# A change to a kernel

A Trainium2 kernel in raw Bass. Each change is traced through the code before it is run; then its result is given, and at the end why.

## The inputs

The reference program's inputs, by name, type and shape:

~~~text
x: float32 [64, 64, 512]
itok_B_0_6: int32 [64]
itok_B_1_198: int32 [64]
cond_1: float32 [64, 1]
itok_B_0_7: int32 [64]
L0_cond_W: float32 [512, 512]
L0_cond_A: float32 [8, 16, 512]
L0_cond_Bm: float32 [8, 512, 16]
L0_cond_scalings: float32 [8]
L1_cond_weights: float32 [200, 64, 64]
L2_cond_Wq: float32 [512, 512]
L2_cond_Wk: float32 [512, 512]
L2_cond_Wv: float32 [512, 512]
L2_cond_Wo: float32 [512, 512]
L3_cond_weights: float32 [8, 64, 64]
~~~

## The kernel

This version passes the check below. Parts that the changes do not touch are left out, as marked.

~~~python
import math
from contextlib import ExitStack
import concourse.bass as bass
from concourse import mybir
F32 = mybir.dt.float32
F32R = mybir.dt.float32r
I32 = mybir.dt.int32
ALU = mybir.AluOpType
ACT = mybir.ActivationFunctionType
AX = mybir.AxisListType
P = 128
SEQS, S, D = 64, 64, 512
NC = D // P
TILES = 2
PT = TILES * P
PAIRS = SEQS * S // PT
PSEQ = PT // S
SEQT = P // S
HEADS, HD = 16, 32
JG = P // HD
HG = 2
ADAPTERS, RANK = 8, 16
MASKED = -1.0e30
BETA_MAX = 4.0
BANK = 512
NW = 5
W0, WQ, WK, WV, WO = range(NW)
OUT, MIX, SC = (0, 1), (2, 3), (4, 5, 6, 7)
X1T, Q, AT = SC[0:2], (OUT[0], MIX[0]), (OUT[1], MIX[1])
SQ = 32
BLOCKS = PT // SQ
DOWN = OUT[1]
def cond_resid_kernel(nc, x, idx0, idx1, cond, idx3, W, A, Bm, scal, w1, Wq, Wk, Wv, Wo, w3, out):
# ... lines 34 to 36 left out
    b_parts = nc.dram_tensor("b_parts", [2, ADAPTERS * RANK, D], F32, kind="Internal").ap()
    x1_rows = nc.dram_tensor("x1_rows", [PAIRS, TILES, P, D], F32, kind="Internal").ap()
    x1_blocks = x1_rows.rearrange("i t (h j) (g n) -> i g j (t h) n", j=SQ, g=JG)
    with ExitStack() as ctx:
        def sb(name, shape, dt=F32):
            return ctx.enter_context(nc.sbuf_tensor(name, shape, dt))
        def sem(name):
            return ctx.enter_context(nc.semaphore(name))
        ctx.enter_context(nc.allow_non_contiguous_dma(reason="a few small tables are loaded once"))
        ident = sb("ident", [P, P])
        still = sb("still", [P, P])
        own = sb("own", [P, S])
        mask = sb("mask", [P, S])
        block_mask = sb("block_mask", [P, P])
        idx0_row = sb("idx0_row", [1, SEQS], I32)
        scal_rows = sb("scal_rows", [P, 1])
        own_rows = sb("own_rows", [PSEQ * RANK, PSEQ])
        own_half = sb("own_half", [PSEQ * RANK, SEQT])
        idx1_row = sb("idx1_row", [1, SEQS], I32)
        idx3_row = sb("idx3_row", [1, SEQS], I32)
        scal_row = sb("scal_row", [1, ADAPTERS])
        cond_row = sb("cond_row", [1, SEQS])
        idx0_first = sb("idx0_first", [1, PSEQ])
        one_row = sb("one_row", [1, P])
        from_adapter = sb("from_adapter", [P, ADAPTERS])
        of_adapter = sb("of_adapter", [P, ADAPTERS])
        adapter_of = sb("adapter_of", [P, 1])
        adapter_from = sb("adapter_from", [P, 1])
        scal_of = sb("scal_of", [P, ADAPTERS])
        chosen = sb("chosen", [P, PSEQ])
        beta = sb("beta", [P, SEQS])
        w_hi = sb("w_hi", [P, NW, NC, D], F32R)
        w_lo = sb("w_lo", [P, NW, NC, D], F32R)
        a_all = sb("a_all", [P, NC, P])
        b_hi = sb("b_hi", [P, D], F32R)
        b_lo = sb("b_lo", [P, D], F32R)
        w_whole = sb("w_whole", [P, NC, NC, P])
        x_in = sb("x_in", [P, BLOCKS, P])
        xT = sb("xT", [P, NC, PT])
        xT_hi = sb("xT_hi", [P, NC, PT], F32R)
        xT_lo = sb("xT_lo", [P, NC, PT], F32R)
        a_sel = sb("a_sel", [P, NC, PSEQ * RANK])
        b_sel = sb("b_sel", [3 * SEQT * RANK, TILES, D], F32R)
        xa_low = sb("xa_low", [PSEQ * RANK, P])
        xa_sum = sb("xa_sum", [PSEQ * RANK, P])
        xa = sb("xa", [PSEQ * RANK, P])
        xa_hi = sb("xa_hi", [PSEQ * RANK, P], F32R)
        xa_parts = sb("xa_parts", [3 * SEQT * RANK, TILES, P], F32R)
        x0 = sb("x0", [P, TILES, D])
        x1_in = sb("x1_in", [P, BLOCKS, P])
        x1_first = x1_in[:].rearrange("p (t b) n -> p t (b n)", t=TILES)
        x1_kept = sb("x1_kept", [P, TILES, D])
        x1T = sb("x1T", [P, NC, PT])
        x1T_hi = sb("x1T_hi", [P, NC, PT], F32R)
        x1T_lo = sb("x1T_lo", [P, NC, PT], F32R)
        qkT = sb("qkT", [P, 2, NC, PT])
        qT = qkT[:, 0]
        kT = qkT[:, 1]
        v = sb("v", [P, TILES, D])
        probs = sb("probs", [P, HG, HEADS * S])
        row_max = sb("row_max", [P, HG, HEADS])
        row_sum = sb("row_sum", [P, HG, HEADS])
        row_inv = sb("row_inv", [P, HG, HEADS])
        probsT = sb("probsT", [P, HG, HEADS * S])
        attnT_hi = sb("attnT_hi", [P, NC, PT], F32R)
        attnT_lo = sb("attnT_lo", [P, NC, PT], F32R)
        x2_y = sb("x2_y", [P, 2, TILES, D])
        x2 = x2_y[:, 0]
        y = x2_y[:, 1]
        x_first = x2_y[:, 1]
        w1_in = sb("w1_in", [P, TILES, S])
        w3_in = sb("w3_in", [P, TILES, S])
        w1_own = sb("w1_own", [P, TILES, S])
        w3_own = sb("w3_own", [P, TILES, S])
        a_nat = v[:, 0, :]
        b_nat = v[:, 1, :].rearrange("p (c n) -> p c n", c=NC)
        b_in = x0[:, 0, :]
        xa_first = x2_y[:, 0, 0, 0:PT]
        xa_first_hi = attnT_hi[:, 0, :]
        xa_first_lo = attnT_lo[:, 0, :]
        def as_stage(ap, pattern):
            return ap.rearrange(pattern, d=D)
        stage = {W0: as_stage(probsT[:], "p t (c d) -> p (t c) d"),
                 WK: as_stage(probs[:], "p t (c d) -> p (t c) d"),
                 WQ: qkT[:].rearrange("p a c n -> p (a c n)").rearrange("p (c d) -> p c d", d=D),
                 WV: probsT[:].rearrange("p t n -> p (t n)").rearrange("p (b n) -> p b n", n=P),
                 WO: x2_y[:].rearrange("p a t d -> p (a t d)").rearrange("p (b n) -> p b n", n=P)}
        def diagonal(n):
            return bass.AP(tensor=probsT, offset=n, ap=[[HG * HEADS * S, P], [D + P, NC], [NC, P // NC]])
        banks = ctx.enter_context(nc.psum_tensor("banks", [P, 8 * BANK], F32))
        bank = [banks[:, b * BANK:(b + 1) * BANK] for b in range(8)]
        idx0_loaded = sem("idx0_loaded")
        cond_loaded = sem("cond_loaded")
        idx0_cast = sem("idx0_cast")
        rows_mm = sem("rows_mm")
        adapter_step = sem("adapter_step")
        scal_step = sem("scal_step")
        chosen_ready = sem("chosen_ready")
        first_lo_done = sem("first_lo_done")
        first_copied = sem("first_copied")
        xa_first_masked = sem("xa_first_masked")
        xa_first_hi_done = sem("xa_first_hi_done")
        xa_first_split = sem("xa_first_split")
        b_in_loaded = sem("b_in_loaded")
        a_loaded = sem("a_loaded")
# ... lines 142 to 215 left out
        y_copied_act = sem("y_copied_act")
        y_copied_dve = sem("y_copied_dve")
        w1_ready = sem("w1_ready")
        w3_ready = sem("w3_ready")
        GROUP_A, GROUP_B = 4, 5
        GROUPS_OF = {W0: range(0, 4), WK: range(6, 10), WQ: range(10, 14)}
        ring = [0, 6, 7, 4, 5, 6, 7, 4, 5, 6, 0, 7, 6, 7]
        XA_FIRST, ROWS = 0, 1
        GROUPS = len(ring)
        def bank_of_group(g):
            return bank[ring[g]]
        def heads(ap):
            return ap.rearrange("p (h k) -> p h k", k=S)
        def tok(t):
            return slice(t * P, (t + 1) * P)
        def half(b):
            return slice(b * 64, (b + 1) * 64)
        def key_columns(m, t, r):
            at = (m // 2 * TILES + t) * P + r * S
            return slice(at, at + S)
        def own_tokens(t, r):
            return slice(t * P + r * S, t * P + (r + 1) * S)
        def attn_of(ap, r):
            return ap.rearrange("p j (t b s) -> p b j t s", t=TILES, b=SEQT)[:, r]
        def attn_bank(r):
            return bank[AT[r]].rearrange("p (j t s) -> p j t s", j=NC, t=TILES)
        def own_blocks(r):
            by_half = x1_in[:].rearrange("p (b h) n -> p b (h n)", h=S // SQ)
            return by_half[:, 0:4:3, :] if r == 0 else by_half[:, 1:3, :]
        def every_fourth(ap, c):
            return ap.rearrange("q (p c) -> q c p", c=NC)[:, c, :]
        def in_rows_of_b(ap):
            return ap.rearrange("q (p c) -> q c p", c=NC)
        def in_chunks(ap):
            return ap.rearrange("p (c n) -> p c n", n=P)
        def after(i, n):
            return not isinstance(i, int) or 0 <= i + n < PAIRS
        def parted(i):
            return isinstance(i, int)
        def out_banks(i):
            return OUT if after(i, 1) else MIX
        def y_banks(i):
            if not isinstance(i, int):
                return Q
            return SC[0:2] if after(i, 2) else OUT
        def last_attn(ap, t, r):
            return ap.rearrange("p j (t b s) -> p j t b s", t=TILES, b=SEQT)[:, :, t, r]
        def last_attn_bank(t, r):
            return bank[SC[TILES * t + r]][:, 0:PT].rearrange("p (j s) -> p j s", j=NC)
        HALF_D = D // 2
        PARTS_V, PARTS_O = range(NC), range(NC, 2 * NC)
        def matrix_part(w, n):
            k = WV if n in PARTS_V else WO
            return w[:, k, :, n % NC * P:(n % NC + 1) * P]
        def whole_part(n):
            return w_whole[:, n % NC]
        block = ctx.enter_context(nc.Block())
        LAST_ALIKE = PAIRS - 4
        def in_steps(engine, step):
            step(0)
            with engine.Fori(1, LAST_ALIKE + 1) as i:
                step(i)
            for i in range(LAST_ALIKE + 1, PAIRS):
                step(i)
        def load_blocks(queue, k, matrix):
            for g in range(JG):
                queue.dma_start(stage[k][g * SQ:(g + 1) * SQ],
                                matrix.rearrange("(b j) (g n) -> g j b n", j=SQ, g=JG)[g]).then_inc(w_loaded[k], 16)
        @block.sync
        def _(sp):
            sp.sem_inc(y_stored, 1)
            def pair_indices(row, rows, i):
                return [sp.value_load(row[0:1, bass.ds(i * PSEQ + n, 1)], min_val=0, max_val=rows - 1)
                        for n in range(PSEQ)]
            def gather(dst, table, at, arrived, moved, which=range(PSEQ)):
                for n in which:
                    t, b = divmod(n, SEQT)
                    sp.dma_start(dst[half(b ^ t if moved else b), t, :],
                                 table[bass.ds(at[n], 1), :, :].rearrange("a c e -> (a c) e")).then_inc(arrived, 16)
            def gather_b(at):
                for n in range(PSEQ):
                    t, b = divmod(n, SEQT)
                    for k, part in enumerate((0, 0, 1)):
                        row = (k * SEQT + b) * RANK
                        sp.dma_start(b_sel[row:row + RANK, t, :].bitcast(F32),
                                     b_parts[part, bass.ds(at[n] * RANK, RANK), :]).then_inc(b_loaded, 16)
            def load_x(i):
                for g in range(JG):
                    sp.dma_start(x_in[g * SQ:(g + 1) * SQ], x_blocks[i, g] if isinstance(i, int)
                                 else x_blocks[bass.ds(i, 1), g].rearrange("a j b n -> (a j) b n"))\
                        .then_inc(x_loaded, 16)
            def one_pair(ap, i, pattern):
                return ap[i] if isinstance(i, int) else ap[bass.ds(i, 1)].rearrange(pattern)
            def store_first_x1():
                sp.wait_ge(x1_first_copied_act, 1)
                sp.wait_ge(x1_first_copied_dve, 1)
                for g in range(JG):
                    rows = slice(g * SQ, (g + 1) * SQ)
                    sp.dma_start(x1_rows[0, :, rows, :].rearrange("t p d -> p t d"), x1_first[rows]).then_inc(x1_stored, 16)
            def store_x1(i):
                sp.wait_ge(x1_copied, SEQT * i)
                for g in range(JG):
                    sp.dma_start(x1_blocks[i, g] if isinstance(i, int)
                                 else x1_blocks[bass.ds(i, 1), g].rearrange("a j b n -> (a j) b n"),
                                 x1_in[g * SQ:(g + 1) * SQ]).then_inc(x1_stored, 16)
            def load_x1_rows(i):
                if after(i, -1):
                    sp.wait_ge(x2_added, TILES * i)
                else:
                    sp.wait_ge(x1_stored, 16 * JG)
                sp.dma_start(x1_kept[:], one_pair(x1_rows, i, "a t p d -> (a t) p d").rearrange("t p d -> p t d"))\
                    .then_inc(x1_kept_loaded, 16)
            def store_y(i):
                sp.wait_ge(y_copied_act, i + 1)
                sp.wait_ge(y_copied_dve, i + 1)
                sp.dma_start(out_v[i] if isinstance(i, int)
                             else out_v[bass.ds(i, 1)].rearrange("a p t d -> (a p) t d"), y).then_inc(y_stored, 16)
            sp.dma_start(idx0_row[:], idx0.rearrange("(a n) -> a n", a=1)).then_inc(idx0_loaded, 16)
            sp.dma_start(scal_row[:], scal.rearrange("(a n) -> a n", a=1)).then_inc(scal_loaded, 16)
            sp.dma_start(cond_row[:], cond.rearrange("n a -> a n")).then_inc(cond_loaded, 16)
            sp.dma_start(idx1_row[:], idx1.rearrange("(a n) -> a n", a=1)).then_inc(w1_loaded, 16)
            sp.dma_start(idx3_row[:], idx3.rearrange("(a n) -> a n", a=1)).then_inc(w3_loaded, 16)
            sp.wait_ge(w1_loaded, 16)
            gather(w1_in, w1, pair_indices(idx1_row, w1.shape[0], 0), w1_loaded, False)
            sp.wait_ge(turned, NC)
            load_blocks(sp, WV, Wv)
            sp.wait_ge(idx0_loaded, 16)
            adapters_of_pair1 = pair_indices(idx0_row, ADAPTERS, 1)
            load_x(1)
            sp.wait_ge(turned_lo, GROUP_B + 1)
            for part, b_part in enumerate((b_hi, b_lo)):
                sp.dma_start(b_parts[part], b_part[:].bitcast(F32)).then_inc(b_parts_stored, 16)
            sp.wait_ge(w3_loaded, 16)
            gather(w3_in, w3, pair_indices(idx3_row, w3.shape[0], 0), w3_loaded, True)
            sp.wait_ge(b_parts_stored, 16 * 2)
            gather_b(adapters_of_pair1)
            def gather_w1(i):
                at = pair_indices(idx1_row, w1.shape[0], i)
                sp.wait_ge(w1_ready, i)
                gather(w1_in, w1, at, w1_loaded, False)
            def turned_in(i):
                sp.wait_ge(x_turned, i - 1)
                load_x(i)
            def gather_own_b(i):
                at = pair_indices(idx0_row, ADAPTERS, i)
                sp.wait_ge(x0_mm, TILES * i)
                gather_b(at)
            gather_w1(1)
            turned_in(2)
            store_first_x1()
            gather_w1(2)
            def step(i):
                if after(i, 3):
                    turned_in(i + 3)
                if after(i, 2):
                    gather_own_b(i + 2)
                if after(i, 1):
                    store_x1(i + 1)
                if after(i, 3):
                    gather_w1(i + 3)
                load_x1_rows(i)
                if after(i, -1):
                    store_y(i - 1)
                if after(i, 1):
                    at3 = pair_indices(idx3_row, w3.shape[0], i + 1)
                    sp.wait_ge(w3_ready, i + 1)
                    gather(w3_in, w3, at3, w3_loaded, True, range(PSEQ - 1))
                    sp.wait_ge(x1_stored, 16 * JG * (i + 2))
                    gather(w3_in, w3, at3, w3_loaded, True, range(PSEQ - 1, PSEQ))
            in_steps(sp, step)
            for t in range(TILES):
                sp.wait_ge(y_copied_act, PAIRS + t)
                if t == 1:
                    sp.wait_ge(y_copied_dve, PAIRS)
                sp.dma_start(out_v[PAIRS - 1][:, t, :], y[:, t, :]).then_inc(y_stored, 16)
            sp.wait_ge(y_stored, 1 + 16 * (PAIRS + 1))
        @block.tensor
        def _(pe):
            def turn(g, pieces, ordered=None):
                earlier = [n for n in range(g) if ring[n] == ring[g]]
                if earlier:
                    pe.wait_ge(turned_lo, earlier[-1] + 1)
                to = in_chunks(bank_of_group(g)) if ordered is None else ordered(bank_of_group(g))
                turn_pieces(g, to, pieces, range(NC))
            def turn_pieces(g, to, pieces, which):
                for c in which:
                    last = nc.tensor.transpose(to[:, c, :], pieces[c], ident[:])
                if which[-1] == NC - 1:
                    last.then_inc(turned, 1)
            def pieces_of(k, dc):
                return [every_fourth(stage[k][:, oc, :], dc) for oc in range(NC)]
            def turn_part(k, dc):
                if dc == 0:
                    if k != W0:
                        pe.wait_ge(w_loaded[k], 16)
                if k == W0:
                    pe.wait_ge(diag_added, dc + 1)
                turn(GROUPS_OF[k][dc], pieces_of(k, dc))
            def stay_busy(n):
                for _ in range(n):
                    nc.tensor.matmul(bank[MIX[0]][:, 0:P], still[:], still[:], start=True, stop=True)
            def turn_first_x():
                pe.wait_ge(x_first_loaded, 16)
                for t in range(TILES):
                    for c in range(NC):
                        last = nc.tensor.transpose(bank[SC[t]][:, c * P:(c + 1) * P],
                                                   every_fourth(x_first[:, t, :], c), ident[:])
                    last.then_inc(xT_mm, 1)
            def spread_rows():
                pe.wait_ge(idx0_cast, 1)
                pe.wait_ge(scal_loaded, 16)
                pe.wait_ge(cond_loaded, 16)
                at = 0
# ... lines 429 to 433 left out
            def first_adapters_down():
                pe.wait_ge(turned_lo, GROUP_A + 1)
                pe.wait_ge(first_copied, TILES)
                for c in range(NC):
                    last = nc.tensor.matmul(bank[XA_FIRST][:, 0:PT], a_all[:, c, :], xT[:, c, :],
                                            start=(c == 0), stop=(c == NC - 1))
                last.then_inc(xa_mm, 1)
# ... lines 441 to 460 left out
            def layer0_part(t, c):
                nc.tensor.matmul(bank[MIX[t]][:], xT_hi[:, c, tok(t)], w_hi[:, W0, c, :],
                                 start=(c == 0), stop=False)
                nc.tensor.matmul(bank[MIX[t]][:], xT_hi[:, c, tok(t)], w_lo[:, W0, c, :],
                                 start=False, stop=False)
                nc.tensor.matmul(bank[MIX[t]][:], xT_lo[:, c, tok(t)], w_hi[:, W0, c, :],
                                 start=False, stop=False)
            def layer0(i):
                pe.wait_ge(xT_split, i)
                for t in range(TILES):
                    for c in range(NC):
                        layer0_part(t, c)
                    adapters_up(i, t)
            def adapters_up(i, t):
                if t == 0:
                    pe.wait_ge(b_loaded, 16 * 3 * PSEQ * i)
                    pe.wait_ge(xa_hi_placed, i)
                    pe.wait_ge(xa_lo_placed, i)
                nc.tensor.matmul(bank[MIX[t]][:], xa_parts[:, t, :], b_sel[:, t, :],
                                 start=False, stop=True).then_inc(x0_mm, 1)
            def mix(rows_of, w_own, out_banks, done):
                for t in range(TILES):
                    for r in range(SEQT):
                        nc.tensor.matmul(bank[out_banks[t]][half(r ^ t), :], w_own[half(r), t, :],
                                         rows_of[half(r), t, :], start=True, stop=True).then_inc(done, 1)
            def layer1_ready(i):
                pe.wait_ge(w1_ready, i + 1)
                pe.wait_ge(x0_copied_act, i + 1)
                pe.wait_ge(x0_copied_dve, i + 1)
            def first_layer1():
                mix(x0, w1_own, MIX, x1_first_mm)
# ... lines 492 to 501 left out
            def turn_first_x1(t):
                for c in range(NC):
                    last = nc.tensor.transpose(bank[X1T[t]][:, c * P:(c + 1) * P], every_fourth(x1_first[:, t, :], c),
                                               ident[:])
                last.then_inc(x1T_mm, 1)
            def project_T(w, out_banks, m, split=None):
                out_ap = bank[out_banks[m // 2]][:, (m % 2) * PT:(m % 2 + 1) * PT]
                cols = slice(m * P, (m + 1) * P)
                for c in range(NC):
# ... lines 511 to 514 left out
                for c in range(NC):
                    last = nc.tensor.matmul(out_ap, w_hi[:, w, c, cols], x1T_lo[:, c, :], start=False,
                                            stop=(c == NC - 1))
                return last
            def key_part(i, m):
                last = project_T(WK, MIX, m, split=TILES * (i + 1) if m == 0 else None)
                if m % 2 == 1:
                    last.then_inc(k_mm, 1)
            def query_part(m, split=None):
                last = project_T(WQ, Q, m, split)
                if m % 2 == 1:
                    last.then_inc(q_mm, 1)
            def values(i, t, x0_of=None):
                if t == 1:
                    if after(i, -1):
                        pe.wait_ge(attn_split, SEQT * i)
                    else:
                        pe.wait_ge(xa_summed, 1)
                for c in range(NC):
                    if x0_of is not None and c == NC - 1:
                        layer1_ready(x0_of)
                    nc.tensor.matmul(bank[OUT[t]][:], x1T_hi[:, c, tok(t)], w_hi[:, WV, c, :],
                                     start=(c == 0), stop=False)
                    nc.tensor.matmul(bank[OUT[t]][:], x1T_hi[:, c, tok(t)], w_lo[:, WV, c, :],
                                     start=False, stop=False)
                    last = nc.tensor.matmul(bank[OUT[t]][:], x1T_lo[:, c, tok(t)], w_hi[:, WV, c, :],
                                            start=False, stop=(c == NC - 1))
                last.then_inc(v_mm, 1)
            def scores(i):
                for mm, k_copied in enumerate((k_copied_act, k_copied_dve)):
                    pe.wait_ge(k_copied, i + 1)
                    pe.wait_ge(q_scaled, 2 * i + mm + 1)
                    for t in range(TILES):
                        for r in range(SEQT):
                            for h in range(2):
                                for j in range(JG):
                                    m, rows = 2 * mm + h, slice(j * HD, (j + 1) * HD)
                                    if not parted(i) and (mm, t, r, h, j) == (1, TILES - 1, SEQT - 1, 1, JG - 1):
                                        pe.wait_ge(y_copied_act, i - 1)
                                        pe.wait_ge(y_copied_dve, i - 1)
                                    last = nc.tensor.matmul(bank[SC[j]][half(h), key_columns(m, t, r)],
                                                            qT[rows, m, own_tokens(t, r)],
                                                            kT[rows, m, own_tokens(t, r)], start=True, stop=True)
                last.then_inc(s_mm, 1)
            def turn_probs(i, g, pieces):
                for at in pieces:
                    n, c = divmod(at, NC)
                    last = nc.tensor.transpose(bank[SC[2 * g + n]][:, c * P:(c + 1) * P],
                                               probs[:, g, at * P:(at + 1) * P], ident[:])
                    if at % NC == NC - 1:
                        last.then_inc(pT_mm, 1)
            def pT_copied(i, groups):
                pe.wait_ge(pT_copied_act, HG * i + groups)
                pe.wait_ge(pT_copied_dve, HG * i + groups)
            def attend():
                for t in range(TILES):
                    for j in range(JG):
                        for r in range(SEQT):
                            for m in range(NC):
                                at = j % 2 * BANK + (m // 2 * TILES + t) * P + m % 2 * S
                                head = (JG * m + j) * HD
                                last = nc.tensor.matmul(
                                    attn_bank(r)[m * HD:(m + 1) * HD, j, t, :], v[half(r), t, head:head + HD],
                                    probsT[half(r), j // 2, at:at + S], start=True, stop=True)
                last.then_inc(av_mm, 1)
            def attend_last():
                for t in range(TILES):
                    for j in range(JG):
                        for r in range(SEQT):
                            for m in range(NC):
                                at = j % 2 * BANK + (m // 2 * TILES + t) * P + m % 2 * S
                                head = (JG * m + j) * HD
                                last = nc.tensor.matmul(
                                    last_attn_bank(t, r)[m * HD:(m + 1) * HD, j, :], v[half(r), t, head:head + HD],
                                    probsT[half(r), j // 2, at:at + S], start=True, stop=True)
                    last.then_inc(av_mm, 1)
            def layer2_out(i, t):
                if after(i, 1):
                    pe.wait_ge(v_copied, TILES * (i + 1) + t + 1)
                    if t == 0:
                        pe.wait_ge(attn_hi_done, SEQT * (i + 1))
                else:
                    pe.wait_ge(attn_hi_done, SEQT * i + t + 1)
                    pe.wait_ge(last_hi_done, t + 1)
                if t == 1 and after(i, 3):
                    pe.wait_ge(xa_summed, i + 3)
                at = bank[out_banks(i)[t]]
                for c in range(NC):
                    nc.tensor.matmul(at[:], attnT_hi[:, c, tok(t)], w_hi[:, WO, c, :], start=(c == 0), stop=False)
                    nc.tensor.matmul(at[:], attnT_hi[:, c, tok(t)], w_lo[:, WO, c, :], start=False, stop=False)
                if not after(i, 1):
                    pe.wait_ge(attn_split, SEQT * (i + t + 1))
                elif t == 0:
                    pe.wait_ge(attn_split, SEQT * (i + 1))
                for c in range(NC):
                    last = nc.tensor.matmul(at[:], attnT_lo[:, c, tok(t)], w_hi[:, WO, c, :],
                                            start=False, stop=(c == NC - 1))
                last.then_inc(x2_mm, 1)
            def layer3_ready(i):
                pe.wait_ge(w3_ready, i + 1)
                pe.wait_ge(x2_added, TILES * (i + 1))
            def layer3(i):
                mix(x2, w3_own, y_banks(i), y_mm)
            def step(i):
                prev, nxt, nxt2 = after(i, -1), after(i, 1), after(i, 2)
                if not prev:
                    pe.wait_ge(part_split, len(PARTS_V))
                values(i, 0)
                if prev:
                    values(i, 1)
                if not nxt:
                    last_step(i)
                    return
                layer0(i + 1)
                if not prev:
                    values(i, 1, x0_of=i + 1)
                    layer1()
                pe.wait_ge(probs_done[0], i + 1)
                turn_probs(i, 0, range(7))
                turn_probs(i, 0, range(7, 8))
                if prev and not nxt2:
                    pe.wait_ge(probs_done[1], i + 1)
                    turn_probs(i, 1, range(7))
                    layer1_ready(i + 1)
                    turn_probs(i, 1, range(7, 8))
                if prev:
                    if nxt2:
                        pe.wait_ge(v_copied, TILES * (i + 1))
                        adapters_down(i + 2, x0_of=i + 1)
                    layer1()
                    for t in range(TILES):
                        layer2_out(i - 1, t)
                if nxt2:
                    pe.wait_ge(probs_done[1], i + 1)
                    turn_probs(i, 1, range(8))
                if not prev:
                    pe.wait_ge(v_copied, TILES)
                    adapters_down(2)
                pe.wait_ge(x1_hi_done, TILES * (i + 2))
                if not prev:
                    query_part(0, split=TILES * 2)
                pe.wait_ge(x1_copied, SEQT * i + 1)
                for m in range(NC):
                    if m == 2:
                        pe.wait_ge(x1_copied, SEQT * (i + 1))
                    key_part(i + 1, m)
                for m in range(NC) if prev else range(1, NC):
                    if m == 2:
                        pe.wait_ge(k_copied_act, i + 2)
                    if prev and m == (1 if parted(i) else 3):
                        pe.wait_ge(k_copied_dve, i + 2)
                        pT_copied(i, HG)
                        layer3_ready(i - 1)
                    query_part(m)
                    if m == (1 if parted(i) else 3):
                        if not prev:
                            pe.wait_ge(k_copied_dve, 2)
                            pT_copied(0, HG)
                            pe.wait_ge(xa_summed, 2)
                        elif parted(i):
                            layer3(i - 1)
                        attend()
                        if not parted(i):
                            pe.wait_ge(q_scaled, 2 * i + 4)
                            pe.sem_inc(queries_scaled, 1)
                            layer3(i - 1)
                if not prev:
                    pe.wait_ge(part_split, len(PARTS_V) + len(PARTS_O))
                elif parted(i):
                    pe.wait_ge(y_copied_act, i)
                    pe.wait_ge(y_copied_dve, i)
                scores(i + 1)
            def last_step(i):
                for t in range(TILES):
                    layer2_out(i - 1, t)
                pe.wait_ge(probs_done[0], i + 1)
                turn_probs(i, 0, range(8))
                pe.wait_ge(probs_done[1], i + 1)
                turn_probs(i, 1, range(8))
                layer3_ready(i - 1)
                layer3(i - 1)
                pT_copied(i, HG)
                attend_last()
            pe.wait_ge(still_set, 1)
            stay_busy(8)
            pe.wait_ge(ident_step, 2)
            turn_first_x()
            pe.wait_ge(consts_step, 13)
            spread_rows()
            stay_busy(3)
            for c in range(NC):
                if c == NC - 1:
                    pe.wait_ge(first_copied, TILES)
                turn_part(W0, c)
            pe.wait_ge(a_loaded, 16)
            turn(GROUP_A, [every_fourth(a_nat, c) for c in range(NC)])
            for c in range(NC):
                pe.wait_ge(turned_lo, GROUPS_OF[W0][c] + 1)
                for t in range(TILES):
                    layer0_part(t, c)
                if c == 0:
                    pe.wait_ge(b_ordered, 1)
                    turn(GROUP_B, [b_nat[:, n, :] for n in range(NC)], in_rows_of_b)
                    first_adapters_down()
                else:
                    turn_part(WK, c - 1)
            first_adapters_up()
            turn_part(WK, 3)
            pe.wait_ge(w_loaded[WQ], 16)
            first_q = GROUPS_OF[WQ][0]
# ... lines 725 to 748 left out
            for t in range(TILES):
                layer2_out(PAIRS - 1, t)
            pe.wait_ge(w3_ready, PAIRS)
            pe.wait_ge(x2_added, TILES * (PAIRS - 1) + 1)
            for r in range(SEQT):
                nc.tensor.matmul(bank[MIX[0]][half(r), :], w3_own[half(r), 0, :], x2[half(r), 0, :],
                                 start=True, stop=True).then_inc(y_mm, 1)
            pe.wait_ge(x2_added, TILES * PAIRS)
            pe.wait_ge(y_copied_act, PAIRS - 1)
            for n, to in enumerate((MIX[1], OUT[0])):
                for r in range(SEQT):
# ... lines 760 to 763 left out
        def _(act):
            def copy(dst, src):
                return nc.scalar.activation(dst, src, ACT.Copy)
            def load_w(k, matrix):
                act.dma_start(stage[k], matrix.rearrange("(c p) d -> p c d", p=P)).then_inc(w_loaded[k], 16)
# ... lines 769 to 773 left out
            def take_hi(g, dst, src=None):
                act.wait_ge(turned, g + 1)
                copy(dst, bank_of_group(g) if src is None else src).then_inc(turned_hi, 1)
            def x_hi(i):
                act.wait_ge(x_turned, i)
                if not (isinstance(i, int) and i == 1):
                    act.wait_ge(x0_mm, TILES * i)
                copy(xT_hi[:], xT[:]).then_inc(xT_hi_done, 1)
            def select_a(i):
                if not (isinstance(i, int) and i == 0):
                    act.wait_ge(xa_mm, i)
                for n in range(PSEQ):
                    at = act.value_load(idx0_row[0:1, bass.ds(i * PSEQ + n, 1)], min_val=0, max_val=ADAPTERS - 1)
                    last = copy(a_sel[:, :, n * RANK:(n + 1) * RANK], a_all[:, :, bass.ds(at * RANK, RANK)])
                last.then_inc(a_ready, 1)
            def xa_low_part(i):
                act.wait_ge(xa_mm, i + 1)
                copy(xa_low[:], bank[DOWN][half(1), 0:P]).then_inc(xa_low_done, 1)
# ... lines 792 to 802 left out
            def x0_copy(i):
                act.wait_ge(x0_mm, TILES * i + 1)
                copy(x0[:, 0, :], bank[MIX[0]]).then_inc(x0_copied_act, 1)
            def first_x1_copy():
                act.wait_ge(x1_first_mm, SEQT)
                copy(x1_first[:, 0, :], bank[MIX[0]]).then_inc(x1_first_copied_act, 1)
            def first_x1T_hi():
                for t in range(TILES):
                    act.wait_ge(x1T_mm, t + 1)
                    copy(x1T_hi[:, :, tok(t)], in_chunks(bank[X1T[t]])).then_inc(x1_hi_done, 1)
            def x1_copy(i):
                act.wait_ge(x1_stored, 16 * JG * i)
                act.wait_ge(x1_turned, PSEQ * i)
                for r in range(SEQT):
                    copy(own_blocks(r), bank[MIX[r]].rearrange("p (t n) -> p t n", t=TILES))\
                        .then_inc(x1_copied, 1)
            def x1T_hi_part(i):
                act.wait_ge(v_mm, TILES * i)
                for t in range(TILES):
                    act.wait_ge(x1_turned, PSEQ * (i - 1) + SEQT * (t + 1))
                    copy(x1T_hi[:, :, tok(t)], x1T[:, :, tok(t)]).then_inc(x1_hi_done, 1)
            def copy_k(i):
                act.wait_ge(k_mm, 2 * i + 1)
                copy(kT[:, 0:2, :], bank[MIX[0]].rearrange("p (m n) -> p m n", n=PT)).then_inc(k_copied_act, 1)
            def copy_v(i, t):
                act.wait_ge(v_mm, TILES * i + t + 1)
                copy(v[:, t, :], bank[OUT[t]]).then_inc(v_copied, 1)
            def exp(i, g):
                act.wait_ge(s_less_max, HG * i + g + 1)
                nc.scalar.activation(probs[:, g, :], probs[:, g, :], ACT.Exp).then_inc(exp_done, 1)
            def copy_pT(i, g):
                act.wait_ge(pT_mm, 2 * (HG * i + g) + 2)
                copy(probsT[:, g, BANK:2 * BANK], bank[SC[2 * g + 1]]).then_inc(pT_copied_act, 1)
            def copy_y(i):
                act.wait_ge(y_stored, 1 + 16 * i)
                act.wait_ge(y_mm, TILES * SEQT * i + SEQT)
                copy(y[:, 0, :], bank[y_banks(i)[0]]).then_inc(y_copied_act, 1)
            def step(i):
                prev, nxt, nxt2 = after(i, -1), after(i, 1), after(i, 2)
                if nxt2:
                    select_a(i + 2)
                copy_v(i, 0)
                exp(i, 0)
                if prev:
                    copy_v(i, 1)
                else:
                    x0_copy(1)
                exp(i, 1)
                if not nxt:
                    last_step(i)
                    return
                if prev:
                    x0_copy(i + 1)
                    copy_pT(i, 0)
# ... lines 857 to 874 left out
                if nxt2:
                    x_hi(i + 2)
                if prev:
                    copy_k(i + 1)
                if prev and parted(i):
                    copy_y(i - 1)
                act.wait_ge(av_mm, i + 1)
                for r in range(SEQT):
                    copy(attn_of(attnT_hi[:], r), attn_bank(r)).then_inc(attn_hi_done, 1)
                if not parted(i):
                    copy_y(i - 1)
            def last_step(i):
                for g in range(HG):
                    copy_pT(i, g)
                copy_y(i - 1)
                for t in range(TILES):
                    act.wait_ge(av_mm, i + t + 1)
                    copy(last_attn(attnT_hi[:], t, 0), last_attn_bank(t, 0)).then_inc(attn_hi_done, 1)
            def part_hi(n):
                act.wait_ge(part_turned, n + 1)
                copy(matrix_part(w_hi, n), whole_part(n)).then_inc(part_hi_done, 1)
            def take_matrix(k):
                for c, g in enumerate(GROUPS_OF[k]):
                    take_hi(g, w_hi[:, k, c, :])
# ... lines 899 to 937 left out
            in_steps(act, step)
            act.wait_ge(y_stored, 1 + 16 * (PAIRS - 1))
            act.wait_ge(y_mm, TILES * SEQT * (PAIRS - 1) + SEQT)
            copy(y[:, 0, :], bank[MIX[0]]).then_inc(y_copied_act, 1)
            act.wait_ge(y_mm, TILES * SEQT * (PAIRS - 1) + 3 * SEQT)
            copy(y[:, 1, HALF_D:D], bank[OUT[0]][:, 0:HALF_D]).then_inc(y_copied_act, 1)
        @block.vector
        def _(dve):
            def copy(dst, src):
                return nc.vector.tensor_copy(dst, src)
            def rest(dst, whole, hi):
                return nc.vector.tensor_tensor(dst, whole, hi.bitcast(F32), ALU.subtract)
            def take_lo(g, dst, hi, src=None):
                dve.wait_ge(turned_hi, g + 1)
                rest(dst, bank_of_group(g) if src is None else src, hi).then_inc(turned_lo, 1)
            def turn_x(i):
                dve.wait_ge(x_loaded, 16 * JG * i)
                dve.wait_ge(xa_mm, i)
                if not (isinstance(i, int) and i == 1):
                    dve.wait_ge(xT_split, i - 1)
                nc.vector.transpose(xT[:].rearrange("p c (b j) -> p b c j", j=SQ),
                                    x_in[:].rearrange("p b (e c) -> p b c e", c=NC)).then_inc(x_turned, 1)
            def x_lo(i):
                dve.wait_ge(xT_hi_done, i)
                rest(xT_lo[:], xT[:], xT_hi[:]).then_inc(xT_split, 1)
            def sum_xa(i):
                dve.wait_ge(xa_low_done, i)
                nc.vector.tensor_tensor(xa_sum[:], bank[DOWN][half(0), 0:P], xa_low[:], ALU.add)\
                    .then_inc(xa_summed, 1)
            def scale_xa(i):
                dve.wait_ge(xa_summed, i)
                nc.vector.tensor_tensor(
                    xa[:].rearrange("p (b s) -> p b s", s=S), xa_sum[:].rearrange("p (b s) -> p b s", s=S),
                    own_half[:].unsqueeze(2).to_broadcast([PSEQ * RANK, SEQT, S]), ALU.mult).then_inc(xa_scaled, 1)
# ... lines 972 to 980 left out
            def x0_copy(i):
                dve.wait_ge(x0_mm, TILES * (i + 1))
                copy(x0[:, 1, :], bank[MIX[1]]).then_inc(x0_copied_dve, 1)
            def first_x1_copy():
                dve.wait_ge(x1_first_mm, TILES * SEQT)
                copy(x1_first[:, 1, :], bank[MIX[1]]).then_inc(x1_first_copied_dve, 1)
            def first_x1T_lo():
                for t in range(TILES):
                    dve.wait_ge(x1_hi_done, t + 1)
                    rest(x1T_lo[:, :, tok(t)], in_chunks(bank[X1T[t]]), x1T_hi[:, :, tok(t)]).then_inc(x1_split, 1)
            def turn_x1(i):
# ... lines 992 to 994 left out
                for t in range(TILES):
                    for r in range(SEQT):
                        nc.vector.transpose(
                            x1T[:, :, own_tokens(t, r ^ t)].rearrange("p c (b j) -> p b c j", j=SQ),
                            bank[MIX[r]][:, t * PT:(t + 1) * PT].rearrange("p (b e c) -> p b c e", b=S // SQ, c=NC))\
                            .then_inc(x1_turned, 1)
            def x1T_lo_part(i):
                dve.wait_ge(x1_hi_done, TILES * (i + 1))
                rest(x1T_lo[:], x1T[:], x1T_hi[:]).then_inc(x1_split, TILES)
            def copy_k(i):
                dve.wait_ge(k_mm, 2 * (i + 1))
                copy(kT[:, 2:4, :], bank[MIX[1]].rearrange("p (m n) -> p m n", n=PT)).then_inc(k_copied_dve, 1)
            def scale_q(i, halves=range(2)):
                for n in halves:
# ... lines 1009 to 1033 left out
            def copy_y(i):
                dve.wait_ge(y_stored, 1 + 16 * i)
                dve.wait_ge(y_mm, TILES * SEQT * (i + 1))
                copy(y[:, 1, :], bank[y_banks(i)[1]]).then_inc(y_copied_dve, 1)
            def add_x1(i, t):
                dve.wait_ge(x1_kept_loaded, 16 * (i + 1))
                dve.wait_ge(x2_mm, TILES * i + t + 1)
                nc.vector.tensor_tensor(x2[:, t, :], bank[out_banks(i)[t]], x1_kept[:, t, :], ALU.add).then_inc(x2_added, 1)
            def copy_pT(i, g):
                dve.wait_ge(pT_mm, 2 * (HG * i + g) + 1)
                copy(probsT[:, g, 0:BANK], bank[SC[2 * g]]).then_inc(pT_copied_dve, 1)
            def step(i):
                prev, nxt, nxt2 = after(i, -1), after(i, 1), after(i, 2)
                for g in range(HG):
                    mask_and_max(i, g)
                if not prev:
                    turn_x(2)
                sums(i, 0)
                if not prev:
                    x0_copy(1)
                sums(i, 1)
                if not nxt:
                    last_step(i)
                    return
                if prev:
                    x0_copy(i + 1)
                    copy_pT(i, 0)
# ... lines 1061 to 1083 left out
                if after(i, 3):
                    turn_x(i + 3)
                if prev:
                    copy_k(i + 1)
                scale_q(i + 1, range(1))
                if not parted(i):
                    scale_q(i + 1, range(1, 2))
                if prev and parted(i):
                    copy_y(i - 1)
                for r in range(SEQT):
                    dve.wait_ge(attn_hi_done, SEQT * i + r + 1)
                    rest(attn_of(attnT_lo[:], r), attn_bank(r), attn_of(attnT_hi[:], r)).then_inc(attn_split, 1)
                if not parted(i):
                    copy_y(i - 1)
                if parted(i):
                    scale_q(i + 1, range(1, 2))
            def last_step(i):
                for t in range(TILES):
                    add_x1(i - 1, t)
                for g in range(HG):
                    copy_pT(i, g)
                copy_y(i - 1)
                for t in range(TILES):
                    dve.wait_ge(av_mm, i + t + 1)
                    copy(last_attn(attnT_hi[:], t, 1), last_attn_bank(t, 1)).then_inc(last_hi_done, 1)
                    dve.wait_ge(attn_hi_done, SEQT * i + t + 1)
                    rest(last_attn(attnT_lo[:], t, 0), last_attn_bank(t, 0), last_attn(attnT_hi[:], t, 0))\
                        .then_inc(attn_split, 1)
                    dve.wait_ge(last_hi_done, t + 1)
                    rest(last_attn(attnT_lo[:], t, 1), last_attn_bank(t, 1), last_attn(attnT_hi[:], t, 1))\
                        .then_inc(attn_split, 1)
            def turn_w(n):
                k, first = (WV, PARTS_V[0]) if n in PARTS_V else (WO, PARTS_O[0])
                if n == first:
                    dve.wait_ge(w_loaded[k], 16 * JG)
                if k == WO:
                    dve.wait_ge(part_split, n - NC + 1)
                blocks = stage[k][:, NC * (n - first):NC * (n - first + 1), :]
                nc.vector.transpose(
                    whole_part(n).rearrange("p c (b j) -> p b c j", j=SQ),
                    blocks.rearrange("p b (e c) -> p b c e" if k == WV else "p b (c e) -> p b c e", c=NC))\
                    .then_inc(part_turned, 1)
            def part_lo(n):
                dve.wait_ge(part_hi_done, n + 1)
                rest(matrix_part(w_lo, n), whole_part(n), matrix_part(w_hi, n)).then_inc(part_split, 1)
            def take_matrix(k):
                for c, g in enumerate(GROUPS_OF[k]):
                    take_lo(g, w_lo[:, k, c, :], w_hi[:, k, c, :])
            nc.vector.memset(still[:], 0.0).then_inc(still_set, 1)
            dve.wait_ge(idx0_loaded, 16)
            copy(idx0_first[:], idx0_row[:, 0:PSEQ]).then_inc(idx0_cast, 1)
            for t in range(TILES):
                dve.wait_ge(first_hi_done, t + 1)
                rest(xT_lo[:, :, tok(t)], in_chunks(bank[SC[t]]), xT_hi[:, :, tok(t)]).then_inc(first_lo_done, 1)
            dve.wait_ge(ident_step, 2)
            dve.wait_ge(w_loaded[W0], 16)
            for n in range(NC):
                columns = ident[:].rearrange("p (e c) -> p c e", c=NC)[:, n, :]
                nc.vector.tensor_tensor(diagonal(n), diagonal(n),
                                        columns.unsqueeze(1).to_broadcast([P, NC, P // NC]), ALU.add)\
                    .then_inc(diag_added, 1)
            dve.wait_ge(consts_step, 13)
            nc.vector.tensor_reduce(adapter_from[:], from_adapter[:], AX.X, ALU.add).then_inc(adapter_step, 1)
            dve.wait_ge(rows_mm, 1)
            nc.vector.tensor_tensor(scal_of[:], bank[ROWS][:, SEQS:SEQS + ADAPTERS], of_adapter[:], ALU.mult)\
                .then_inc(scal_step, 1)
            dve.wait_ge(adapter_step, 1)
            nc.vector.tensor_scalar(adapter_of[:], adapter_from[:], 1.0, None, ALU.subtract).then_inc(adapter_step, 1)
            dve.wait_ge(scal_step, 1)
            nc.vector.tensor_reduce(scal_rows[:], scal_of[:], AX.X, ALU.add).then_inc(scal_step, 1)
            dve.wait_ge(adapter_step, 2)
            nc.vector.tensor_tensor(chosen[:], bank[ROWS][:, SEQS + ADAPTERS:SEQS + ADAPTERS + PSEQ],
                                    adapter_of[:].to_broadcast([P, PSEQ]), ALU.is_equal).then_inc(chosen_ready, 1)
            take_matrix(W0)
            dve.wait_ge(turned_hi, GROUP_A + 1)
            copy(a_all[:, 2:4, :], in_chunks(bank_of_group(GROUP_A))[:, 2:4, :]).then_inc(turned_lo, 1)
            dve.wait_ge(turned_hi, GROUP_B + 1)
            nc.vector.scalar_tensor_tensor(b_lo[:], bank_of_group(GROUP_B), scal_rows[:, 0:1], b_hi[:].bitcast(F32),
                                           ALU.mult, ALU.subtract).then_inc(turned_lo, 1)
            dve.wait_ge(xa_mm, 1)
            dve.wait_ge(chosen_ready, 1)
            nc.vector.tensor_tensor(
                xa_first.rearrange("p (q s) -> p q s", s=S), bank[XA_FIRST][:, 0:PT].rearrange("p (q s) -> p q s", s=S),
                chosen[:].unsqueeze(2).to_broadcast([P, PSEQ, S]), ALU.mult).then_inc(xa_first_masked, 1)
            dve.wait_ge(xa_first_hi_done, 1)
            rest(xa_first_lo, xa_first, xa_first_hi).then_inc(xa_first_split, 1)
            for c in range(3):
                take_lo(GROUPS_OF[WK][c], w_lo[:, WK, c, :], w_hi[:, WK, c, :])
# ... lines 1172 to 1179 left out
            def by_tile(ap, t, r):
                return ap.rearrange("p (i t r) -> p i t r", t=TILES, r=SEQT)[:, :, t, r]
# ... lines 1182 to 1198 left out
            for t in range(TILES):
                add_x1(PAIRS - 1, t)
            dve.wait_ge(y_mm, TILES * SEQT * (PAIRS - 1) + 2 * SEQT)
            dve.wait_ge(y_stored, 1 + 16 * (PAIRS - 1))
            copy(y[:, 1, 0:HALF_D], bank[MIX[1]][:, 0:HALF_D]).then_inc(y_copied_dve, 1)
        @block.gpsimd
        def _(pool):
            def add_identity(dst, src):
                return nc.gpsimd.tensor_tensor(dst[:], src[:], own[:].unsqueeze(1).to_broadcast([P, TILES, S]),
                                               ALU.add)
            def build_w1(i):
                if isinstance(i, int) and i == 1:
                    pool.wait_ge(x1_first_mm, TILES * SEQT)
                elif not (isinstance(i, int) and i == 0):
                    pool.wait_ge(x1_mm, i - 1)
                pool.wait_ge(w1_loaded, 16 * (1 + PSEQ) + 16 * PSEQ * i)
                add_identity(w1_own, w1_in).then_inc(w1_ready, 1)
            def build_w3(i):
                if not (isinstance(i, int) and i == 0):
                    pool.wait_ge(y_mm, TILES * SEQT * i)
                pool.wait_ge(w3_loaded, 16 * (1 + PSEQ) + 16 * PSEQ * i)
                add_identity(w3_own, w3_in).then_inc(w3_ready, 1)
            def with_rows(op, g, rows, done):
                nc.gpsimd.tensor_tensor(heads(probs[:, g, :]), heads(probs[:, g, :]),
                                        rows[:, g, :].unsqueeze(2).to_broadcast([P, HEADS, S]), op).then_inc(done, 1)
            def step(i):
                for g in range(HG):
                    pool.wait_ge(s_max, HG * i + g + 1)
                    with_rows(ALU.subtract, g, row_max, s_less_max)
                pool.wait_ge(inv_done, HG * i + 1)
                with_rows(ALU.mult, 0, row_inv, probs_done[0])
                if after(i, 2):
                    build_w1(i + 2)
                build_w3(i)
# ... lines 1233 to 1268 left out
_INS = ['x', 'itok_B_0_6', 'itok_B_1_198', 'cond_1', 'itok_B_0_7', 'L0_cond_W', 'L0_cond_A', 'L0_cond_Bm',
        'L0_cond_scalings', 'L1_cond_weights', 'L2_cond_Wq', 'L2_cond_Wk', 'L2_cond_Wv', 'L2_cond_Wo',
        'L3_cond_weights']
_OUTS = [((64, 64, 512), 'float32')]
def kernel(**inputs):
# ... lines 1274 to 1279 left out
    for name in _INS:
        a = _np.ascontiguousarray(inputs[name])
        arrays[f"in_{name}_dram"] = a
        args.append(nc.dram_tensor(f"in_{name}_dram", a.shape, _mybir.dt.from_np(a.dtype), kind="ExternalInput").ap())
    for i, (shape, dtype) in enumerate(_OUTS):
        dt = _mybir.dt.from_np(_np.dtype(dtype))
        args.append(nc.dram_tensor(f"out_{i}_dram", shape, dt, kind="ExternalOutput").ap())
# ... lines 1287 to 1291 left out
~~~

## The check

Each version is built for the chip and then run in the instruction-level simulator with its race detector on. The run must end, and the outputs must be finite and agree with the reference within bounds. A version can fail by a data race, a semaphore race, a deadlock, NaN or inf, wrong values, a read of memory that it has not written, or a refusal by the build. The simulator fills memory that was never written with NaN and refuses most reads of bytes that still belong to an earlier tile.

## Change 1, to the kernel above

~~~diff
--- before.py
+++ after.py
@@ -75,6 +75,8 @@
         xT = sb("xT", [P, NC, PT])
         xT_hi = sb("xT_hi", [P, NC, PT], F32R)
         xT_lo = sb("xT_lo", [P, NC, PT], F32R)
+        attnT_hi = sb("attnT_hi", [P, NC, PT], F32R)
+        attnT_lo = sb("attnT_lo", [P, NC, PT], F32R)
         a_sel = sb("a_sel", [P, NC, PSEQ * RANK])
         b_sel = sb("b_sel", [3 * SEQT * RANK, TILES, D], F32R)
         xa_low = sb("xa_low", [PSEQ * RANK, P])
@@ -98,8 +100,6 @@
         row_sum = sb("row_sum", [P, HG, HEADS])
         row_inv = sb("row_inv", [P, HG, HEADS])
         probsT = sb("probsT", [P, HG, HEADS * S])
-        attnT_hi = sb("attnT_hi", [P, NC, PT], F32R)
-        attnT_lo = sb("attnT_lo", [P, NC, PT], F32R)
         x2_y = sb("x2_y", [P, 2, TILES, D])
         x2 = x2_y[:, 0]
         y = x2_y[:, 1]
@@ -551,7 +551,6 @@
                                     m, rows = 2 * mm + h, slice(j * HD, (j + 1) * HD)
                                     if not parted(i) and (mm, t, r, h, j) == (1, TILES - 1, SEQT - 1, 1, JG - 1):
                                         pe.wait_ge(y_copied_act, i - 1)
-                                        pe.wait_ge(y_copied_dve, i - 1)
                                     last = nc.tensor.matmul(bank[SC[j]][half(h), key_columns(m, t, r)],
                                                             qT[rows, m, own_tokens(t, r)],
                                                             kT[rows, m, own_tokens(t, r)], start=True, stop=True)
@@ -625,6 +624,8 @@
                 if not nxt:
                     last_step(i)
                     return
+                if not parted(i):
+                    pe.wait_ge(y_copied_dve, i)
                 layer0(i + 1)
                 if not prev:
                     values(i, 1, x0_of=i + 1)
~~~

### Trace

1. The hunks in order.
 - Hunks 1 and 2 move the `sb` calls for `attnT_hi` and `attnT_lo` (each [P, NC, PT] F32R) from after `probsT` to after `xT_lo`.
 - Hunk 3 drops `pe.wait_ge(y_copied_dve, i - 1)` before the last score matmul in `scores`. It concerns bank `SC[3]`, which is bank 7, and the unparted trips.
 - Hunk 4 adds, in the PE `step`, `if not parted(i): pe.wait_ge(y_copied_dve, i)` between `values(i, 1)` and `layer0(i + 1)`.

2. Does the move change space or names? Each tensor takes 4 * 256 * 4 = 4096 bytes per partition before and after, so the sum is equal. The aliases `xa_first_hi = attnT_hi[:, 0, :]` and `xa_first_lo` are defined further down, after both positions. The hand-built pattern in `diagonal(n)` names `tensor=probsT` with an offset inside that tensor, and its row length `HG * HEADS * S` is unchanged, so it still reads and writes `probsT`. No printed view crosses from one tensor into its neighbour. The move is neutral.

3. Constants: PT = 256 and PAIRS = 64 * 64 / 256 = 16, so LAST_ALIKE = 12. `in_steps` calls `step(0)`, a `Fori` over 1 to 12, then `step(13)`, `step(14)` and `step(15)`. `parted(i)` is `isinstance(i, int)`, so the new wait exists exactly for trips 1 to 12.

4. What did the removed wait ask for? The call is `scores(i + 1)`, so its argument is the step index plus one, and `y_copied_dve, i - 1` there means a value equal to the step index. In trip 1 it asked for 1, at the end of the PE step. The new wait in `step(i)` also asks for the step index: the value is the same, but the place is much earlier.

5. Who raises `y_copied_dve`? `copy_y` on DVE ends with `.then_inc(y_copied_dve, 1)`. Its calls are `copy_y(i - 1)` in each DVE step with a previous pair, plus one copy at the tail. DVE step 0 makes none, because `if prev and parted(i)` needs `prev` and the `not parted(i)` branch excludes an integer 0. Hence the value on entry to trip 1 is 0, and trip 1's own `copy_y(0)` brings it to 1. SP agrees with this count: `store_y(i - 1)` waits for `y_copied_dve` at i before storing pair i - 1.

6. Can `copy_y(0)` run before PE passes the new wait in trip 1? It first waits `y_mm` at `TILES * SEQT * (i + 1)`, which is 2 * 2 * 1 = 4. The increments of `y_mm` come from `mix(x2, w3_own, y_banks(i), y_mm)` in `layer3`, four per call, and from the tail matmuls. In PE step 0 the only layer3 branch is `elif parted(i): layer3(i - 1)` under `if not prev`, so it is not taken. In trip 1, `layer3(i - 1)` stands after `attend()`, in the `query_part` loop at m = 3. That is behind the new wait in PE's own stream.

7. The trip 1 chain follows. PE holds at `y_copied_dve >= 1`. DVE cannot finish `copy_y(0)` until `y_mm` is 4. `y_mm` stays 0 until PE issues `layer3(0)`, which PE reaches only after the wait. That closes a cycle between two engines. No other printed increment of either semaphore can break it: the preload at the start of SP is `sp.sem_inc(y_stored, 1)`, another semaphore.

8. For a middle trip, say 6, the value on entry would be 5 (copies of pairs 0 to 4) and the wait asks for 6, given by `copy_y(5)`, which needs `y_mm` at 24 from `layer3(5)` in that same trip. Trip 12 likewise would have 11 and ask for 12. The request is one too high at that place in every trip, so it is not merely a first-trip matter. Steps 13 to 15 carry no such wait.

9. Could the removed wait cause a race first? In trips 1 to 12, `y_banks(i - 1)` is Q = (bank 0, bank 2), since the argument is not an integer, so DVE's y copy reads bank 2, while scores write banks 4 to 7. The next PE writer of bank 2 is the following trip's `layer0` (MIX[0]). All of that lies after the stop in trip 1 and is never reached. `values(1, 0)` and `values(1, 1)`, just ahead of the new wait, are unchanged.

10. Lines of `layer1`, `adapters_down`, DVE `step` and the tail are partly left out. The printed `layer3` call and the SP store counts fix the values used here. The forecast is a deadlock in the first loop trip, on every schedule, ahead of any ordering fault from the dropped wait.

Verdict before the run: it deadlocks (chance of passing: 2 in 100).

### Result

The version deadlocked.

~~~text
DeadlockException: Deadlock detected!
simulate(): machine quiescent with 7 timeline(s) still parked — deadlock:
  Core 0: PE waits for DVE, DVE waits for PE.
  The program has branches, so an instruction said to be still to come may never run.
  Core 0: PE is stuck at I-1941 (RegisterAlu, just before kernel.py:462): y_copied_dve (Sem194) is 0 and must be >= 1. DVE I-4202 (TensorCopy, kernel.py:948) would add 1, but comes 36 instructions after I-4117, where DVE is stuck; 4 more instructions would add to it.
  Core 0: DVE is stuck at I-4117 (TensorCopy, kernel.py:948): x0_mm (Sem141) is 4 and must be >= 6. PE I-1960 (Matmult, kernel.py:479) would add 1, but comes 15 instructions after I-1941, where PE is stuck; 5 more instructions would add to it.
  Core 0: PL is stuck at I-4715 (FusedRegOps, just before kernel.py:1208): x1_mm (Sem143) is 1 and must be >= 2. PE I-2032 (Matmult, kernel.py:498) would add 1, but comes 80 instructions after I-1941, where PE is stuck; 2 more instructions would add to it.
  Core 0: ACT is stuck at I-3665 (Activation, kernel.py:767): x0_mm (Sem141) is 4 and must be >= 5. PE I-1960 (Matmult, kernel.py:479) would add 1, but comes 15 instructions after I-1941, where PE is stuck; 5 more instructions would add to it.
  Core 0: SP is stuck at I-4594 (FusedRegOps, just before kernel.py:300): x0_mm (Sem141) is 4 and must be >= 6. PE I-1960 (Matmult, kernel.py:479) would add 1, but comes 15 instructions after I-1941, where PE is stuck; 5 more instructions would add to it.
~~~

## Trying a fix

Steps 6 to 8 found it: PE's line has y_copied_dve at 0 needing 1, and the printed adder waits behind x0_mm, which needs PE's later matmuls. Bank 2 needs only pair i - 2's copy, in step 13 too. y_stored proves it without a wait for zero.

~~~diff
--- before.py
+++ after.py
@@ -625,6 +625,6 @@
                     last_step(i)
                     return
-                if not parted(i):
-                    pe.wait_ge(y_copied_dve, i)
+                if prev:
+                    pe.wait_ge(y_stored, 1 + 16 * (i - 1))
                 layer0(i + 1)
                 if not prev:
~~~

Trip 1 asks for 1, the preload; trip i then asks for the store of pair i - 2, which SP issues in step i - 1 after `y_copied_dve` reaches i - 1. Step 13 also waits before overwriting bank 2, last read by `copy_y(11)`. The next store depends on `layer3(i - 1)`, after the wait, so its increments cannot race. Left-out lines and waiting for the whole store remain the risk, a modest one. Chance of passing: 86 in 100.

The patched version passed the check.

The run confirms that the cycle is gone and that no race shows in the simulator; it was not run on a chip. The patch adds more order than needed: `layer0` now waits for pair i - 2's whole store, not only DVE's copy. `if prev` also covers step 14, where `y_banks(12)` is `SC[0:2]`, so bank 2 needs no such wait. Whether step 13's wait was necessary was not tested alone, nor were hunks 1 and 2.

## Why change 1 failed

The deciding rule comes from the code: a wait cannot be met by an increment that depends on work behind it. Before the change the same count was asked for after `layer3(i - 1)`, at the last score matmul. That wait also kept the next `layer0` off bank 2, in step 13 as well. A chip would hang too; the Trainium skill's page "Debugging Trainium Hangs" lists unsatisfiable waits as a cause.

The trace in hindsight. The forecast of a deadlock in the first loop trip was right. Steps 5 to 8 decided it, and their outcome holds; the patched version asks at the new place for the store of pair i - 2, and so for the i - 1 copies that step 8's "one too high" points to.

The trace took the longer way round through `y_mm`; the message names the shorter edge through `x0_mm`, which the printed `x0_copy(i + 1)` already shows. Two details of step 6 are off without changing its outcome: `copy_y` waits for `y_stored` before `y_mm`, which the preload meets for pair 0, and the query loop has a second `layer3` call, under `if not parted(i)`, which step 0 does not take either. Step 1 ties the dropped wait to `SC[3]`, bank 7, where it stood; what it protected is bank 2, as step 9 brings out. Step 8 notes that steps 13 to 15 have no such wait, but not that step 13's `layer0` follows trip 12's `copy_y(11)` out of bank 2. The failing run never got that far, and the patched version covers it.

To carry over. When a wait is moved earlier in a loop body, recount the semaphore at the new place on the first trip: if the increment it asks for is produced in the same trip by work behind the wait, the wait must stand after that work or, where the previous trip's work is enough, ask for that instead, by a lower count, a seeded semaphore with every other waiter shifted, or another semaphore that follows that work. Then check the first step after the loop, which the moved wait may no longer cover.
